# A change to a kernel

A Trainium2 kernel in raw Bass. Each change is traced through the code before it is run; then its result is given, and at the end why.

## The inputs

From the reference program:

~~~python
kernel_name = 'mk_cond_resid_d4_seqx_r4_c012d0'
~~~

The reference program's inputs, by name, type and shape:

~~~text
x: float32 [64, 64, 512]
itok_B_0_15: int32 [64]
itok_B_0_6: int32 [64]
itok_Bx257_0_4111: int32 [64, 257]
itok_B_37_3939: int32 [64]
itok_B_0_7: int32 [64]
fside_8xS_0: float32 [8, 64]
L0_cond_W: float32 [16, 512, 512]
L0_cond_b: float32 [16, 512]
L1_cond_W: float32 [512, 512]
L1_cond_A: float32 [8, 16, 512]
L1_cond_Bm: float32 [8, 512, 16]
L1_cond_scalings: float32 [8]
L2_cond_Wq: float32 [512, 512]
L2_cond_Wk: float32 [256, 512]
L2_cond_Wv: float32 [256, 512]
L2_cond_Wo: float32 [512, 512]
L2_cond_q_norm_scale: float32 [64]
L2_cond_k_norm_scale: float32 [64]
L2_cond_k_blocks: float32 [4112, 4, 16, 64]
L2_cond_v_blocks: float32 [4112, 4, 16, 64]
L3_cond_weights: float32 [8, 64, 64]
~~~

## The kernel

This version passes the check below. Parts that the changes do not touch are left out, as marked.

~~~python
import concourse.bass as bass
from concourse import mybir
from contextlib import ExitStack
F32 = mybir.dt.float32
F32R = mybir.dt.float32r
I32 = mybir.dt.int32
ALU = mybir.AluOpType
ACT = mybir.ActivationFunctionType
AX = mybir.AxisListType
NB, T, D = 64, 64, 512
P = 128
DC = D // P
NP = NB // 2
NE, NA, RANK, NS = 16, 8, 16, 8
H, G, HD = 8, 4, 64
GP = G // 2
BLK, NSLOT, NBLK = 16, 257, 4112
WIN = 256
NK = WIN + T
KVD = 2 * G * HD
WSLOT = (WIN + T) // BLK + 1
NWIN = 254
RUNS = T // BLK + 1
NRUN = NB * RUNS
PREP_STEP = NP - 22
MERGE_PARTS = 4
ROW_STEP = NP - 5
# ... lines 28 to 31 left out
BITS = 9
ROWLEN = NK + 2 ** BITS
def build(nc, a):
    ctx = ExitStack()
    with ctx:
        def sb(name, shape, dt=F32, scope=ctx):
            return scope.enter_context(nc.sbuf_tensor(name, shape, dt))
        def sem(name):
            return ctx.enter_context(nc.semaphore(name))
# ... lines 41 to 43 left out
        writer = nc.dram_tensor("writer", (NBLK, BLK), I32).ap()
        tok_dram = nc.dram_tensor("tok_dram", (NB, RUNS * BLK), F32).ap()
        blk_dram = nc.dram_tensor("blk_dram", (NB, RUNS), F32).ap()
        ident = sb("ident", [P, P])
# ... lines 48 to 50 left out
        gain_in = sb("gain_in", [P, 2, HD])
# ... lines 52 to 56 left out
        scol = sb("scol", [P, 24])
        icol = sb("icol", [P, 16], I32)
        kvl_row = sb("kvl_row", [P, NB], I32)
        ad_row = sb("ad_row", [P, NB], I32)
        fcols = sb("fcols", [P, 12])
        mrow = sb("mrow", [P, RUNS * BLK])
        run_row = sb("run_row", [P, NRUN])
        win_i = sb("win_i", [P, 2, WSLOT], I32)
        win_f = sb("win_f", [P, 2, WSLOT])
        tok1 = sb("tok1", [P, RUNS * BLK])
        tmp1 = sb("tmp1", [P, RUNS * BLK])
# ... lines 68 to 70 left out
        merged = sb("merged", [P, 3, BLK])
        merged2 = sb("merged2", [P, 3, BLK])
        merged_i = sb("merged_i", [P, 3, BLK], I32)
# ... lines 74 to 76 left out
        table_i = sb("table_i", [P, WSLOT, BLK], I32)
        rows = [sb(f"rows{i}", [P, ROWLEN]) for i in range(2)]
        shifted = sb("shifted", [P, ROWLEN])
        bits = sb("bits", [P, BITS])
        none_i = sb("none_i", [P, NBLK * BLK // P], I32)
        ring = sb("ring", [P, 4, DC * D])
        xt = sb("xt", [P, 2, DC, P])
        x_in = sb("x_in", [P, 2, D])
        bias_in = sb("bias_in", [P, 2, D])
        cs = sb("cs", [P, 2, P])
        xb = x_in
        x1 = sb("x1", [P, 2, D])
        xam = sb("xam", [P, 2, P])
        x2 = sb("x2", [P, 2, D])
# ... lines 91 to 97 left out
        q_rot = sb("q_rot", [P, 2, D])
        kv_out = sb("kv_out", [P, 2, KVD])
        q_t = sb("q_t", [P, 2, 2, DC, T])
        stage = sb("stage", [P, DC * (2 * D + KVD)])
        w1_stage = stage[:, 0:DC * D].rearrange("p (c n) -> p c n", c=DC)
        wqkv_stage = stage[:, DC * D:].rearrange("p (c n) -> p c n", c=DC)
        wo_stage = w1_stage
        tok_row = stage[:, 0:NRUN * BLK].rearrange("p (r o) -> p r o", o=BLK)
        with ExitStack() as first:
            w1_hi, w1_lo = (sb(n, [P, DC, D], F32R, first) for n in ("w1_hi", "w1_lo"))
            wqkv_hi, wqkv_lo = (sb(n, [P, DC, D + KVD], F32R, first) for n in ("wqkv_hi", "wqkv_lo"))
            lora_a = sb("lora_a", [P, DC, P], F32, first)
            lora_b = sb("lora_b", [P, D], F32, first)
# ... lines 111 to 113 left out
        wo_hi, wo_lo = (sb(n, [P, DC, D], F32R) for n in ("wo_hi", "wo_lo"))
# ... lines 115 to 123 left out
        pt2 = sb("pt2", [T, 2, 2, P])
        ot_hi, ot_lo = (sb(n, [P, 2, DC, P], F32R) for n in ("ot_hi", "ot_lo"))
        x2_in, x3, x4 = x_in, bias_in, x1
        bd = sb("bd", [P, 2, P])
        sbias = sb("sbias", [P, 2, 1])
        idx_now = sb("idx_now", [P, 4, 5], I32)
        kv = ring[:, :, 0:3 * KVD].rearrange("p s (c n) -> p s c n", c=3)
# ... lines 131 to 144 stand in the diff
        t2_done, qkv_done, t3_done = sem("t2_done"), sem("qkv_done"), sem("t3_done")
        x1_ready, xam_ready, x2_ready = sem("x1_ready"), sem("xam_ready"), sem("x2_ready")
        ss_ready, ab_ready = sem("ss_ready"), sem("ab_ready")
        wo_hi_ready, wo_lo_ready, othi_ready = sem("wo_hi_ready"), sem("wo_lo_ready"), sem("othi_ready")
        w_hi_ready, w1_lo_ready, wqkv_lo_ready = sem("w_hi_ready"), sem("w1_lo_ready"), sem("wqkv_lo_ready")
        x1hi_ready, x1lo_ready, x2hi_ready, x2lo_ready = (sem(n) for n in ("x1hi_ready", "x1lo_ready", "x2hi_ready", "x2lo_ready"))
        x1t_ready, qt_ready, sqv_ready = sem("x1t_ready"), sem("qt_ready"), sem("sqv_ready")
        xb_ready, tab_ready, rms_a, rms_ready = sem("xb_ready"), sem("tab_ready"), sem("rms_a"), sem("rms_ready")
        rot_sum, rot_ready = sem("rot_sum"), sem("rot_ready")
        st_x2 = [sem(f"st_x2{i}") for i in range(2)]
        st_kv = [sem(f"st_kv{i}") for i in range(2)]
        st_q = [sem(f"st_q{i}") for i in range(2)]
        ld_q = [sem(f"ld_q{i}") for i in range(4)]
        ld_pair = [sem(f"ld_pair{i}") for i in range(2)]
        idx_copied = sem("idx_copied")
        g_old = [sem(f"g_old{i}") for i in range(4)]
        g_new = [sem(f"g_new{i}") for i in range(4)]
        s_done, kt_done, pt_done, pv_done = sem("s_done"), sem("kt_done"), sem("pt_done"), sem("pv_done")
        wo_done, l3_done = sem("wo_done"), sem("l3_done")
        mask_ready, sm_ready, recip_ready = sem("mask_ready"), sem("sm_ready"), sem("recip_ready")
        pt_ready, pt2_ready, ot_ready = sem("pt_ready"), sem("pt2_ready"), sem("ot_ready")
        x3_ready, x4_ready = sem("x3_ready"), sem("x4_ready")
# ... lines 167 to 173 stand in the diff
                step(n, n // slots, n % slots)
            with eng.Fori(first // slots, last // slots) as j:
                for s in range(slots):
                    step(j * slots + s, j, s)
            for n in range(last, end):
                step(n, n // slots, n % slots)
        def on(n, lag, count):
            return not isinstance(n, int) or 0 <= n - lag < count
        def wait(eng, semaphore, value):
            if not isinstance(value, int) or value > 0:
                eng.wait_ge(semaphore, value)
        waits_passed = {"pool": sem("pool_waits_passed"), "dve": sem("dve_waits_passed")}
        def wait_alone(eng, name, semaphore, value):
            wait(eng, semaphore, value)
            if not isinstance(value, int):
                eng.sem_inc(waits_passed[name], 1)
        block = ctx.enter_context(nc.Block())
        @block.sync
        def _(sp):
# ... lines 193 to 230 stand in the diff
                if on(k, 3, NP):
                    t = (s + 1) % 2
                    sp.wait_ge(x2_ready, k - 2)
                    sp.dma_start(x2_dram[bass.ds(k - 3, 1)].rearrange("o p d -> (o p) d"), x2[:, t, :]).then_inc(st_x2[t], 16)
                if on(k, 4, NP):
                    sp.wait_ge(rot_ready, k - 3)
                    sp.wait_ge(sqv_ready, k - 3)
                    sp.dma_start(new_rows[bass.ds((k - 4) * P, P), :], kv_out[:, s, :]).then_inc(st_kv[s], 16)
            for k in range(2, 4):
                phase_one(k, k // 2, k % 2)
            sp.dma_start(band[:, :], a["band"]).then_inc(ld_late, 16)
            sp.dma_start(neg_iota[:, :], a["negiota"]).then_inc(ld_late, 16)
            sp.wait_ge(pool_set, 1)
            sp.dma_start(writer.rearrange("n o -> (n o)").rearrange("(p m) -> p m", p=P), none_i[:, :]).then_inc(none_stored, 16)
            sp.wait_ge(cols_i, 1)
            sp.dma_start(tok_dram, tok1[0:NB, :]).then_inc(runs_stored, 16)
# ... lines 247 to 253 stand in the diff
            with sp.Fori(2, NP // 2) as j:
                for s in range(2):
                    phase_one(j * 2 + s, j, s)
            sp.wait_ge(merged_ready, 1)
            sp.dma_start(wo_stage, a["wo"]).then_inc(ld_wo, 16)
# ... lines 259 to 264 left out
            def load_queries(b, s):
                wait(sp, s_done, b * G - 3 * G if not isinstance(b, int) or b >= 4 else 0)
                src = q_dram[bass.ds(b, 1)].rearrange("o p (g m) -> (o p) g m", g=GP)
# ... lines 268 to 272 left out
            def phase_two(b, j, s):
                if on(b, -2, NB):
                    load_queries(b + 2, (s + 2) % 4)
                if s % 2 == 0 and on(b, 6, NB):
                    k, t = (b // 2 if isinstance(b, int) else j * 2 + s // 2) - 3, 1 - s // 2
                    sp.wait_ge(x4_ready, k + 1)
                    sp.dma_start(a["out"][bass.ds(k, 1)].rearrange("o p d -> (o p) d"), x4[:, t, :]).then_inc(st_out[t], 16)
                if s % 2 == 0 and on(b, 2, NB):
                    k, t = (b // 2 if isinstance(b, int) else j * 2 + s // 2) - 1, 1 - s // 2
                    wait(sp, x4_ready, k - 1)
                    sp.dma_start(x2_in[:, t, :], x2_dram[bass.ds(k, 1)].rearrange("o p d -> (o p) d")).then_inc(ld_pair[t], 16)
                    for h in range(2):
                        u = sp.value_load(ids_sb[0:1, 1, bass.ds(k * 2 + h, 1)], min_val=0, max_val=NS - 1)
                        sp.dma_start(bd[T * h:T * h + T, t, T * h:T * h + T],
                                     a["w3"][bass.ds(u, 1)].rearrange("o c d -> (o c) d")).then_inc(ld_pair[t], 16)
                        sp.dma_start(sbias[T * h:T * h + T, t, :],
                                     a["b3"][bass.ds(u, 1)].rearrange("o d n -> (o d) n")).then_inc(ld_pair[t], 16)
# ... lines 290 to 292 left out
                sp.wait_ge(st_kv[t], NP // 2 * 16)
            sp.wait_ge(writer_stored, 48)
            sp.wait_ge(none_stored, 16)
        @block.gpsimd
# ... lines 297 to 306 stand in the diff
                for m in range(3):
                    n = P if m < 2 else NB
                    pool.indirect_dma_start(out=writer, out_offset=bass.IndirectOffsetOnAxis(ap=wr_idx[0:n, m:m + 1], axis=0),
                                            in_=merged_i[0:n, m, :], in_offset=None,
                                            bounds_check=NBLK - 1, oob_is_err=False).then_inc(writer_stored, 16)
            def load_writers(w0, w1):
                pool.wait_ge(writer_stored, 48)
                for w in range(w0, w1):
                    pool.indirect_dma_start(out=table_i[:, w, :], out_offset=None, in_=writer,
                                            in_offset=bass.IndirectOffsetOnAxis(ap=win_i[:, 0, w:w + 1], axis=0)).then_inc(
                                                table_loaded, 16)
# ... lines 318 to 327 stand in the diff
                if on(k, 2, NP):
                    pool.wait_ge(ss_ready, k - 1)
                    nc.gpsimd.tensor_tensor(rms[:, s, :], ss[:, s, :], neg_half[:, :], ALU.pow).then_inc(rms_ready, 1)
                    pool.wait_ge(ab_ready, k - 1)
                    wait(pool, rot_ready, k - 2)
                    nc.gpsimd.tensor_tensor(rot[:, :, :], rot_a[:, :, :], rot_b[:, :, :], ALU.add).then_inc(rot_sum, 1)
# ... lines 334 to 337 left out
                    nc.gpsimd.tensor_tensor(q_rot[:, s, :].rearrange("p (g d) -> p g d", d=HD), rot[:, 0:8, :],
                                            rms[:, s, 0:8].unsqueeze(2).to_broadcast([P, 8, HD]), ALU.mult)
                    nc.gpsimd.tensor_tensor(kv_out[:, s, 0:256].rearrange("p (g d) -> p g d", d=HD), rot[:, 8:12, :],
                                            rms[:, s, 8:12].unsqueeze(2).to_broadcast([P, 4, HD]), ALU.mult).then_inc(rot_ready, 1)
                if on(k, -1, NP):
                    sum_x_bias(k + 1, j + s, 1 - s)
                if on(k, 0, NP):
                    wait(pool, ab_ready, k - 1)
                    nc.gpsimd.tensor_tensor(tab[:, s, :, :, :].rearrange("p w f n -> p w (f n)"),
                                            gains[:, :, :, :].rearrange("p w f n -> p w (f n)"),
                                            cs[:, s, :].unsqueeze(1).to_broadcast([P, 2, P]), ALU.mult).then_inc(tab_ready, 1)
                if isinstance(k, int) and k in SIDE:
                    SIDE[k]()
            sum_x_bias(0, 0, 0)
            pool.wait_ge(gains_ready, 1)
            loop(pool, phase_one, 2, 4, NP + 2, PREP_STEP)
# ... lines 354 to 359 left out
            def gather_old(b, j, s):
                wait_alone(pool, "pool", pv_done, 2 * b - 6 if not isinstance(b, int) or b >= 4 else 0)
                nc.gpsimd.tensor_copy(idx_now[:, s, :], idx[:, bass.ds(b, 1), :].rearrange("p o n -> p (o n)")).then_inc(idx_copied, 1)
                wait_alone(pool, "pool", idx_copied, b + 1)
                for c in range(2):
                    pool.indirect_dma_start(out=kv[:, s, c, :], out_offset=None, in_=a["kvrows"],
                                            in_offset=bass.IndirectOffsetOnAxis(ap=idx_now[:, s, c:c + 1], axis=0)).then_inc(g_old[s], 16)
            def gather_new(b, j, s):
                pool.indirect_dma_start(out=kv[0:T, s, 2, :], out_offset=None, in_=new_rows,
                                        in_offset=bass.IndirectOffsetOnAxis(ap=idx_now[0:T, s, 4:5], axis=0)).then_inc(g_new[s], 16)
                wait_alone(pool, "pool", g_old[s], 32 * (j + 1))
                for c in range(2):
                    pool.indirect_dma_start(out=kv[:, s, c, :], out_offset=None, in_=new_rows,
                                            in_offset=bass.IndirectOffsetOnAxis(ap=idx_now[:, s, 2 + c:3 + c], axis=0),
                                            bounds_check=NB * T - 1, oob_is_err=False).then_inc(g_new[s], 16)
# ... lines 375 to 387 left out
                    phase_two(j * 4 + s, j, s)
        @block.tensor
        def _(pe):
# ... lines 391 to 397 stand in the diff
                    for c in range(DC):
                        for h in range(2):
                            last = nc.tensor.matmul(ps_l0[T * h:T * h + T, :], xt[:, s, c, T * h:T * h + T],
                                                    ring[:, 2 * s + h, c * D:(c + 1) * D], start=(c == 0), stop=(c == DC - 1))
                    last.then_inc(l0_done, 1)
                if on(k, 1, NP):
                    pe.wait_ge(x2_ready, k)
                    wait(pe, x2lo_ready, k - 1)
                    for c in range(DC):
                        last = nc.tensor.transpose(ps_t2[:, c * P:(c + 1) * P], x2[:, r, c * P:(c + 1) * P], ident[:, :])
                    last.then_inc(t2_done, 1)
                if isinstance(k, int) and k == NP:
                    pe.wait_ge(rows_ready, 1)
                    pe.wait_ge(x1hi_ready, NP)
                    for c in range(3):
                        n = P if c < 2 else T
                        last = nc.tensor.transpose(ps_t1[0:n, c * P:(c + 1) * P], rows[1][:, c * P:c * P + n], ident[:, :])
                    last.then_inc(idx_t, 1)
                if on(k, 2, NP):
                    pe.wait_ge(rot_ready, k - 1)
                    wait(pe, qt_ready, k - 2)
                    for c in range(DC):
                        last = nc.tensor.transpose(ps_t3[:, c * P:(c + 1) * P], q_rot[:, s, c * P:(c + 1) * P], ident[:, :])
                    last.then_inc(t3_done, 1)
                if on(k, 0, NP):
# ... lines 423 to 429 stand in the diff
                if on(k, 1, NP):
                    pe.wait_ge(x2hi_ready, k)
# ... lines 432 to 444 stand in the diff
                        for c in range(DC):
                            last = nc.tensor.matmul(ps_out[:, :], x2t_hi[:, c, :], wqkv_lo[:, c, n0:n0 + D], start=False, stop=(c == DC - 1))
                    last.then_inc(qkv_done, 1)
# ... lines 448 to 453 stand in the diff
                    wait(pe, x2_ready, k)
                    if isinstance(k, int) and k == 0:
                        pe.wait_ge(w_hi_ready, 1)
                        pe.wait_ge(w1_lo_ready, 1)
                    pe.wait_ge(x1hi_ready, k + 1)
                    pe.wait_ge(x1lo_ready, k + 1)
                    for x_part, w_part in ((x1t_hi, w1_hi), (x1t_hi, w1_lo), (x1t_lo, w1_hi)):
                        for c in range(DC):
# ... lines 462 to 467 stand in the diff
            pe.wait_ge(x2_ready, NP)
            pe.wait_ge(ab_ready, NP)
            pe.wait_ge(sqv_ready, NP)
            pe.wait_ge(qt_ready, NP)
            pe.wait_ge(ld_late, 2 * 16)
            def transpose_keys(b, j, s, p):
# ... lines 474 to 477 left out
                for c in range(3):
                    n = P if c < 2 else T
                    last = nc.tensor.transpose(ps_kt[:, c * P:c * P + n], kv[0:n, s, c, p * P:(p + 1) * P], ident[0:n, 0:n])
# ... lines 481 to 483 left out
            def phase_two(b, j, s):
                r = (s - 1) % 4
                first_half, second_half = s % 2 == 1 and on(b, 3, NB), s % 2 == 0 and on(b, 4, NB)
                pair = (b // 2 if isinstance(b, int) else j * 2 + s // 2) - (1 if s % 2 else 2)
# ... lines 488 to 496 left out
                def transpose_probs(p):
# ... lines 498 to 500 left out
                    for q in range(2):
                        for c in range(3):
                            n = P if c < 2 else T
                            dst = ps_pt[p][:, (q * 2 + c) * P:(q * 2 + c + 1) * P] if c < 2 else \
                                ps_pt2[0:T, (p * 2 + q) * P:(p * 2 + q + 1) * P]
                            last = nc.tensor.transpose(dst, prob[:, r % 2, 2 * p + q, c * P:c * P + n], ident[:, :])
                    last.then_inc(pt_done, 1)
                def values(p):
# ... lines 509 to 512 left out
                    for c in range(3):
                        n = P if c < 2 else T
# ... lines 515 to 538 left out
                if first_half:
                    pe.wait_ge(ot_ready, 2 * pair + 2)
                    if isinstance(b, int) and b == 3:
# ... lines 542 to 553 left out
                if second_half:
                    pe.wait_ge(x3_ready, pair + 1)
                    pe.wait_ge(ld_pair[pair_s], PAIR_DMAS * 16 * j)
                    nc.tensor.matmul(ps_x[:, :], bd[:, pair_s, :], x3[:, pair_s, :], start=True, stop=True).then_inc(l3_done, 1)
# ... lines 558 to 564 stand in the diff
                if on(k, 1, NP):
                    act.wait_ge(t2_done, k)
                    wait(act, qkv_done, k - 1)
                    nc.scalar.activation(x2t_hi[:, :, :].rearrange("p c t -> p (c t)"), ps_t2[:, :], ACT.Copy).then_inc(x2hi_ready, 1)
                if on(k, 2, NP):
                    act.wait_ge(t3_done, k - 1)
                    wait(act, st_q[s], 16 * j - 16)
                    nc.scalar.activation(q_t[:, s, :, :, :], ps_t3[:, :].rearrange("p (c h t) -> p h c t", c=DC, h=2),
                                         ACT.Copy).then_inc(qt_ready, 1)
                if on(k, 0, NP):
                    act.wait_ge(t1_done, k + 1)
                    wait(act, h_done, k)
# ... lines 577 to 584 stand in the diff
                                  q_t[:, s, :, :, :].rearrange("p h c t -> p h (c t)")).then_inc(st_q[s], 16)
                if on(k, 1, NP):
                    act.wait_ge(qkv_done, k)
                    wait(act, ss_ready, k - 1)
# ... lines 589 to 591 left out
                    nc.scalar.activation(kv_out[:, r, 256:512], ps_kv[:, 256:512], ACT.Copy).then_inc(sqv_ready, 1)
            loop(act, phase_one, 2, 4, NP + 2, NP)
            def copy_keys(b, s, p):
                act.wait_ge(kt_done, 2 * b + p + 1)
                wait(act, s_done, G * b - G if not isinstance(b, int) or b >= 2 else 0)
                nc.scalar.activation(kt[:, s % 2, p, :], ps_kt[:, 0:NK], ACT.Copy).then_inc(kt_ready, 1)
            act.wait_ge(ld_wo, 16)
            act.wait_ge(h_done, NP)
            act.wait_ge(qkv_done, NP)
            nc.scalar.activation(wo_hi[:, :, :], wo_stage, ACT.Copy).then_inc(wo_hi_ready, 1)
            for p in range(GP):
                copy_keys(0, 0, p)
            def phase_two(b, j, s):
# ... lines 605 to 609 left out
                def copy_own(p):
                    act.wait_ge(pt_done, 2 * b - 1 + p)
                    wait(act, pv_done, 2 * b - 3 + p)
                    nc.scalar.activation(pt2[:, p, :, :].rearrange("p q t -> p (q t)"),
                                         ps_pt2[0:T, p * 2 * P:(p + 1) * 2 * P], ACT.Copy).then_inc(pt2_ready, 1)
# ... lines 615 to 628 left out
                if on(b, 1, NB):
                    pair = (b - 1) // 2 if isinstance(b, int) else j * 2 + (s - 1) // 2
# ... lines 631 to 633 left out
                    nc.scalar.activation(ot_hi[:, ((s - 1) % 4) // 2, :, T * h:T * h + T],
                                         ps_o[:, 0:2 * P].rearrange("p (c t) -> p c t", c=2 * GP), ACT.Copy).then_inc(othi_ready, 1)
            loop(act, phase_two, 4, 4, NB + 1, NB - 4)
        @block.vector
        def _(dve):
            chain = [0]
            def link(ins):
                chain[0] += 1
                ins.then_inc(dv, 1)
                dve.wait_ge(dv, chain[0])
# ... lines 644 to 666 stand in the diff
            for w, g in ((0, -1.0 / 16.0), (1, 1.0)):
                for f, half, sign in ((0, 0, 1.0), (1, 1, 1.0), (2, 1, -1.0), (3, 0, 1.0)):
                    link(V.tensor_scalar(gains[:, w, f, :], gain_in[:, w, 32 * half:32 * half + 32], g * sign, None, ALU.mult))
# ... lines 670 to 675 stand in the diff
                V.tensor_copy(scol[:, 5:6], scol[:, 3:4]).then_inc(cols_i, 1)
                for m in range(3):
                    for h in range(2 if m < 2 else 1):
                        link(V.tensor_copy(run_col[T * h:T * h + T, m:m + 1], win_f[T * h:T * h + T, 1, 2 * m + h:2 * m + h + 1]))
            def merge_runs(m, part):
# ... lines 681 to 684 left out
                for o in range(BLK * part // MERGE_PARTS, BLK * (part + 1) // MERGE_PARTS):
                    link(V.tensor_tensor_reduce(later[0:n, :], same[0:n, m, :], tok_row[0:n, :, o], 1.0, 0.0, ALU.mult, ALU.max,
                                                accum_out=merged[0:n, m, o:o + 1]))
                if part == MERGE_PARTS - 1:
                    name_writers(m, n)
            def count_later(m, n):
                link(V.tensor_scalar(same[0:n, m, :], blk_row[0:n, :], run_col[0:n, m:m + 1], None, ALU.is_equal))
                link(V.scalar_tensor_tensor(later[0:n, :], run_row[0:n, :], fcols[0:n, R0 + m:R0 + m + 1], same[0:n, m, :],
                                            ALU.is_gt, ALU.mult, accum_out=cnt[0:n, m:m + 1]))
            def name_writers(m, n):
                link(V.scalar_tensor_tensor(wr_idx[0:n, m:m + 1], cnt[0:n, m:m + 1], 8192.0, run_col[0:n, m:m + 1], ALU.mult, ALU.add))
                link(V.tensor_scalar(merged2[0:n, m, :], merged[0:n, m, :], 0.0, NONE + 1.0, ALU.is_equal, ALU.mult))
                link(V.scalar_tensor_tensor(merged_i[0:n, m, :], merged[0:n, m, :], -1.0, merged2[0:n, m, :], ALU.add, ALU.add))
                if m == 2:
                    V.tensor_copy(scol[:, 6:7], scol[:, 3:4]).then_inc(merged_ready, 1)
            def make_rows():
                link(V.memset(rows[0][:, NEGLEN:], 0.0))
                link(V.tensor_scalar(win_f[:, 0, :], win_f[:, 0, :], float(BLK), None, ALU.mult))
                link(V.tensor_tensor(rows[0][0:NB, WIN:NEGLEN].rearrange("p (w o) -> p w o", o=BLK),
                                     win_f[0:NB, 0, :].unsqueeze(2).to_broadcast([NB, WSLOT, BLK]),
                                     mrow[0:NB, 0:BLK].unsqueeze(1).to_broadcast([NB, WSLOT, BLK]), ALU.add))
                dve.wait_ge(table_loaded, 16 * WSLOT)
                link(V.tensor_copy(rows[0][NB:P, WIN:NEGLEN], table_i[NB:P, :, :].rearrange("p w o -> p (w o)")))
                link(V.tensor_copy(rows[0][:, 0:WIN], rows[0][:, WIN:WIN + 1].to_broadcast([P, WIN])))
            def shift_rows(part):
                for i in range(3 * part, 3 * part + 3):
                    n = BITS - 1 - i
                    size = NK + 2 ** n - 1
                    src, dst = rows[i % 2], rows[(i + 1) % 2]
                    link(V.tensor_tensor(shifted[:, 0:size], src[:, 2 ** n:2 ** n + size], src[:, 0:size], ALU.subtract))
                    link(V.scalar_tensor_tensor(dst[:, 0:size], shifted[:, 0:size], bits[:, n:n + 1], src[:, 0:size], ALU.mult, ALU.add))
                if part == 2:
                    V.tensor_copy(scol[:, 7:8], scol[:, 3:4]).then_inc(rows_ready, 1)
            def take_indices():
                dve.wait_ge(idx_t, 1)
                tview = ps_t1[:, :].rearrange("p (c w b) -> p c w b", c=4, w=2)
                for c, w, col in ((0, 0, 0), (1, 0, 1), (0, 1, 2), (1, 1, 3)):
# ... lines 722 to 728 stand in the diff
                for part in range(MERGE_PARTS):
                    SIDE[PREP_STEP + MERGE_PARTS * m + part] = lambda m=m, part=part: merge_runs(m, part)
            def phase_one(k, j, s):
                r = 1 - s
                if on(k, 0, NP):
# ... lines 734 to 737 left out
                    V.tensor_tensor(x1[:, s, :], ps_l0[:, :], xb[:, s, :], ALU.add).then_inc(x1_ready, 1)
                if on(k, 1, NP):
                    dve.wait_ge(x2hi_ready, k)
                    V.tensor_tensor(x2t_lo[:, :, :].rearrange("p c t -> p (c t)"), ps_t2[:, :],
                                    x2t_hi[:, :, :].rearrange("p c t -> p (c t)").bitcast(F32), ALU.subtract).then_inc(x2lo_ready, 1)
                if on(k, 0, NP):
                    dve.wait_ge(x1t_ready, k + 1)
                    V.tensor_tensor(x1t_lo[:, :, :], x1t[:, :, :], x1t_hi[:, :, :].bitcast(F32), ALU.subtract).then_inc(x1lo_ready, 1)
                if isinstance(k, int) and k in SIDE:
                    SIDE[k]()
                if on(k, 0, NP):
                    dve.wait_ge(la_done, k + 1)
                    wait(dve, h_done, k - 1)
                    V.tensor_tensor(xam[:, s, :].rearrange("p (h t) -> p h t", h=2), ps_la[:, 0:P].rearrange("p (h t) -> p h t", h=2),
                                    lora_mask[:, bass.ds(k * 2, 2)].unsqueeze(2).to_broadcast([P, 2, T]), ALU.mult).then_inc(xam_ready, 1)
                if on(k, 1, NP):
                    dve.wait_ge(sqv_ready, k)
                    wait(dve, rms_ready, k - 2)
                    V.tensor_reduce(ss[:, r, :], sq[:, :, :], AX.X, ALU.add).then_inc(rms_a, 1)
                    dve.wait_ge(rms_a, k)
                    V.tensor_scalar(ss[:, r, :], ss[:, r, :], 1.0 / HD, EPS, ALU.mult, ALU.add).then_inc(ss_ready, 1)
                    dve.wait_ge(tab_ready, k)
                    wait(dve, rot_sum, k - 1)
                    for w, src, g0, n in ((0, ps_q, 0, 8), (1, ps_kv, 8, 4)):
                        u = src[:, 0:n * HD].rearrange("p (g d) -> p g d", d=HD)
                        t = tab[:, r, w, :, :]
                        V.tensor_tensor(rot_a[:, g0:g0 + n, :], u, t[:, 0:2, :].rearrange("p f n -> p (f n)").unsqueeze(1).to_broadcast(
                            [P, n, HD]), ALU.mult)
                        V.tensor_tensor(rot_b[:, g0:g0 + n, 0:32], u[:, :, 32:64], t[:, 2, :].unsqueeze(1).to_broadcast([P, n, 32]), ALU.mult)
                        last = V.tensor_tensor(rot_b[:, g0:g0 + n, 32:64], u[:, :, 0:32], t[:, 3, :].unsqueeze(1).to_broadcast([P, n, 32]),
                                               ALU.mult)
                    last.then_inc(ab_ready, 1)
                if on(k, 0, NP):
                    dve.wait_ge(h_done, k + 1)
# ... lines 772 to 777 stand in the diff
                V.scalar_tensor_tensor(mask[:, s % 2, :], neg_iota[:, :], thr[:, bass.ds(b, 1)], band[:, :],
                                       ALU.add, ALU.max).then_inc(mask_ready, 1)
            dve.wait_ge(ld_late, 2 * 16)
            make_mask(0, 0)
            dve.wait_ge(wo_hi_ready, 1)
            V.tensor_tensor(wo_lo[:, :, :], wo_stage, wo_hi[:, :, :].bitcast(F32), ALU.subtract).then_inc(wo_lo_ready, 1)
            def phase_two(b, j, s):
# ... lines 785 to 788 left out
                def split_outputs():
                    dve.wait_ge(othi_ready, b)
                    h, t = (s - 1) % 2, ((s - 1) % 4) // 2
                    V.tensor_tensor(ot_lo[:, t, :, T * h:T * h + T], ps_o[:, 0:2 * P].rearrange("p (c t) -> p c t", c=2 * GP),
                                    ot_hi[:, t, :, T * h:T * h + T].bitcast(F32), ALU.subtract).then_inc(ot_ready, 1)
                turn = s % 2 == 0 and on(b, 4, NB)
                pair, pair_s = (b // 2 if isinstance(b, int) else j * 2 + s // 2) - 2, s // 2
                def masked(g):
                    dve.wait_ge(s_done, G * b + g + 1)
                    wait_alone(dve, "dve", e_ready, G * b + g - 2 * G + 1)
                    V.tensor_tensor_reduce(sm[:, s % 2, g, :], ps_s[g % 2][:, 0:NK], mask[:, s % 2, :], 1.0, 3.0e38,
                                           ALU.add, ALU.min, accum_out=neg_max[:, s % 2, g:g + 1]).then_inc(sm_ready, 1)
# ... lines 801 to 811 left out
                if on(b, 0, NB):
# ... lines 813 to 816 left out
                    for g in range(G):
                        V.tensor_scalar(prob[:, s % 2, g, :], prob[:, s % 2, g, :], recip[:, s % 2, g:g + 1], None,
                                        ALU.mult).then_inc(prob_ready, 1)
                if turn:
                    dve.wait_ge(wo_done, pair + 1)
                    dve.wait_ge(ld_pair[pair_s], PAIR_DMAS * 16 * j)
                    V.tensor_tensor(x3[:, pair_s, :], ps_x[:, :], x2_in[:, pair_s, :], ALU.add).then_inc(x3_ready, 1)
# ... lines 824 to 827 left out
                if turn:
# ... lines 829 to 831 left out
                    V.scalar_tensor_tensor(x4[:, pair_s, :], ps_x[:, :], sbias[:, pair_s, 0:1], x3[:, pair_s, :],
                                           ALU.add, ALU.add).then_inc(x4_ready, 1)
            loop(dve, phase_two, 4, 8, NB + 3, NB - 4)
def kernel(x, itok_B_0_15, itok_B_0_6, itok_Bx257_0_4111, itok_B_37_3939, itok_B_0_7, fside_8xS_0, L0_cond_W, L0_cond_b,
# ... lines 836 to 844 left out
    padded = np.concatenate([table, np.repeat(table[:, -1:], NWIN + WSLOT - 1 - NSLOT, axis=1)], axis=1)
    windows = np.lib.stride_tricks.sliding_window_view(padded, WSLOT, axis=1)
    wq = np.asarray(L2_cond_Wq).reshape(GP, 2, 2, HD, DC, P).transpose(5, 4, 0, 2, 1, 3)
    wo = np.asarray(L2_cond_Wo).reshape(D, GP, 2, 2, HD).transpose(2, 4, 1, 3, 0)
    kvrows = np.concatenate([np.asarray(t).transpose(0, 2, 1, 3).reshape(NBLK * BLK, G * HD)
                             for t in (L2_cond_k_blocks, L2_cond_v_blocks)], axis=1)
    arrays = {
        "x": A(x.reshape(NP, P, D)),
        "xt": A(x.reshape(NP, P, P, DC).transpose(0, 2, 3, 1)),
        "ids": A(ids),
        "kvl": A(np.asarray(itok_B_37_3939)),
        "adapter": A(np.asarray(itok_B_0_6)),
        "windows": A(windows.reshape(NB * NWIN, WSLOT)),
        "scal": A(np.repeat(np.asarray(L1_cond_scalings), RANK)[:, None]),
        "qn": A(np.asarray(L2_cond_q_norm_scale)),
        "kn": A(np.asarray(L2_cond_k_norm_scale)),
        "w0": A(np.asarray(L0_cond_W).reshape(NE, P, DC * D)),
        "b0": A(np.asarray(L0_cond_b)),
        "w1": A(np.asarray(L1_cond_W).reshape(D, DC, P).transpose(2, 1, 0)),
# ... lines 864 to 876 left out
    fcols = np.zeros((P, 12), np.float32)
# ... lines 878 to 900 left out
~~~

## The check

Each version is built for the chip and then run in the instruction-level simulator with its race detector on. The run must end, and the outputs must be finite and agree with the reference within bounds. A version can fail by a data race, a semaphore race, a deadlock, NaN or inf, wrong values, a read of memory that it has not written, or a refusal by the build. The simulator fills memory that was never written with NaN and refuses most reads of bytes that still belong to an earlier tile. The race detector takes semaphore waits and drains, with what follows from them, as order. Queue order serves between TensorE's matmuls and transposes, except in the row-tile case below; on another engine it does not order a compute instruction's write after an earlier compute instruction's read, whatever the distance. It also counts as data races, when nothing orders them, two engines on one PSUM bank and 32-partition quadrant, reads included; two matmuls from different row tiles of one tiling mode into one bank and quadrant; and two Pool instructions in which different Q7 cores both read or both write the same 16 partitions, the cores being counted from each operand's start partition. A wait on an engine's compute instruction covers its earlier compute instructions. Most reads of SBUF or PSUM bytes last written under another tensor's name are refused, padding included.

## Change 1, to the kernel above

~~~diff
--- before.py
+++ after.py
@@ -131,14 +131,15 @@
         ps = [ctx.enter_context(nc.psum_tensor(f"ps{i}", [P, 512], F32)) for i in range(8)]
         ps_l0, ps_t2, ps_t3, ps_t1, ps_q, ps_kv, ps_la, ps_l1 = ps
         ps_s, ps_kt, ps_pt, ps_pt2, ps_o, ps_x = ps[0:2], ps[2], ps[3:5], ps[5], ps[6], ps[7]
-        ld_ids, ld_small, ld_w1, ld_wqkv, ld_late, ld_wo = (sem(n) for n in (
-            "ld_ids", "ld_small", "ld_w1", "ld_wqkv", "ld_late", "ld_wo"))
+        ld_ids, ld_small, ld_ident, ld_la, ld_w1, ld_lb, ld_wq, ld_wkv, ld_late, ld_wo = (sem(n) for n in (
+            "ld_ids", "ld_small", "ld_ident", "ld_la", "ld_w1", "ld_lb", "ld_wq", "ld_wkv", "ld_late", "ld_wo"))
         cols_i, win_idx_ready, win_loaded = sem("cols_i"), sem("win_idx_ready"), sem("win_loaded")
         dv = sem("dv")
         pool_set, gains_ready = sem("pool_set"), sem("gains_ready")
         runs_stored, runs_loaded, none_stored = sem("runs_stored"), sem("runs_loaded"), sem("none_stored")
         merged_ready, writer_stored, table_loaded = sem("merged_ready"), sem("writer_stored"), sem("table_loaded")
         rows_ready, idx_t, idx_ready = sem("rows_ready"), sem("idx_t"), sem("idx_ready")
+        ld_xt = [sem(f"ld_xt{i}") for i in range(2)]
         ld_in = [sem(f"ld_in{i}") for i in range(2)]
         ld_w0 = [sem(f"ld_w0{i}") for i in range(4)]
         l0_done, t1_done, la_done, h_done = sem("l0_done"), sem("t1_done"), sem("la_done"), sem("h_done")
@@ -167,7 +168,7 @@
         e_ready, kt_ready, prob_ready = sem("e_ready"), sem("kt_ready"), sem("prob_ready")
         st_out = [sem(f"st_out{i}") for i in range(2)]
         SMALL_DMAS = 10
-        IN_DMAS = 6
+        IN_DMAS = 5
         PAIR_DMAS = 5
         def loop(eng, step, slots, first, end, last):
             for n in range(first):
@@ -193,38 +194,25 @@
             sp.dma_start(ids_sb[:, :, :], a["ids"]).then_inc(ld_ids, 16)
             for h in range(2):
                 sp.dma_start(icol[T * h:T * h + T, 0:1], a["kvl"].rearrange("(b o) -> b o", o=1)).then_inc(ld_small, 16)
-            sp.dma_start(fcols[:, :], a["fcols"]).then_inc(ld_small, 16)
-            sp.dma_start(mrow[:, :], a["mrow"]).then_inc(ld_small, 16)
-            sp.dma_start(run_row[:, :], a["runrow"]).then_inc(ld_small, 16)
-            sp.dma_start(kvl_row[:, :], a["kvl"].partition_broadcast(P)).then_inc(ld_small, 16)
-            sp.dma_start(ad_row[:, :], a["adapter"].partition_broadcast(P)).then_inc(ld_small, 16)
-            sp.dma_start(scol[:, 0:1], a["scal"]).then_inc(ld_small, 16)
-            sp.dma_start(gain_in[:, 0, :], a["qn"].partition_broadcast(P)).then_inc(ld_small, 16)
-            sp.dma_start(gain_in[:, 1, :], a["kn"].partition_broadcast(P)).then_inc(ld_small, 16)
             sp.wait_ge(ld_ids, 16)
             def load_in(k, j, s):
                 wait(sp, l0_done, k - 1)
                 wait(sp, x1_ready, k - 1)
                 wait(sp, tab_ready, k - 1)
-                sp.dma_start(xt[:, s, :, :], a["xt"][bass.ds(k, 1)].rearrange("o p c t -> (o p) c t")).then_inc(ld_in[s], 16)
-                sp.dma_start(x_in[:, s, :], a["x"][bass.ds(k, 1)].rearrange("o p d -> (o p) d")).then_inc(ld_in[s], 16)
+                if on(k, 2, NP):
+                    sp.dma_start(xt[:, s, :, :], a["xt"][bass.ds(k, 1)].rearrange("o p c t -> (o p) c t")).then_inc(ld_xt[s], 16)
+                    sp.dma_start(x_in[:, s, :], a["x"][bass.ds(k, 1)].rearrange("o p d -> (o p) d")).then_inc(ld_in[s], 16)
                 for h in range(2):
                     e = sp.value_load(ids_sb[0:1, 0, bass.ds(k * 2 + h, 1)], min_val=0, max_val=NE - 1)
                     sp.dma_start(ring[:, 2 * s + h, :], a["w0"][bass.ds(e, 1)].rearrange("o p n -> (o p) n")).then_inc(
                         ld_w0[2 * s + h], 16)
                     sp.dma_start(bias_in[T * h:T * h + T, s, :], a["b0"][bass.ds(e, 1)].rearrange(
                         "o d -> (o d)").partition_broadcast(T)).then_inc(ld_in[s], 16)
+                for h in range(2):
                     p0 = sp.value_load(ids_sb[0:1, 2, bass.ds(k * 2 + h, 1)], min_val=0, max_val=NSLOT * BLK - T)
                     sp.dma_start(cs[T * h:T * h + T, s, :], a["rope"][bass.ds(p0, T), :]).then_inc(ld_in[s], 16)
             load_in(0, 0, 0)
-            sp.dma_start(ident[:, :], a["ident"]).then_inc(ld_w1, 16)
-            sp.dma_start(lora_a[:, :, :], a["la"]).then_inc(ld_w1, 16)
-            sp.dma_start(w1_stage, a["w1"]).then_inc(ld_w1, 16)
-            sp.dma_start(lora_b[:, :], a["lb"]).then_inc(ld_w1, 16)
             load_in(1, 0, 1)
-            sp.dma_start(wqkv_stage[:, :, 0:D], a["wq"]).then_inc(ld_wqkv, 16)
-            sp.dma_start(wqkv_stage[:, :, D:D + 256], a["wk"]).then_inc(ld_wqkv, 16)
-            sp.dma_start(wqkv_stage[:, :, D + 256:], a["wv"]).then_inc(ld_wqkv, 16)
             def phase_one(k, j, s):
                 if on(k, 0, NP):
                     load_in(k, j, s)
@@ -247,7 +235,7 @@
             sp.dma_start(blk_dram, win_f[0:NB, 1, 0:RUNS]).then_inc(runs_stored, 16)
             sp.wait_ge(runs_stored, 32)
             sp.wait_ge(w1_lo_ready, 1)
-            sp.wait_ge(wqkv_lo_ready, 1)
+            sp.wait_ge(wqkv_lo_ready, 2)
             sp.dma_start(tok_row.rearrange("p r o -> p (r o)"), tok_dram.rearrange("b n -> (b n)").partition_broadcast(P)).then_inc(
                 runs_loaded, 16)
             sp.dma_start(blk_row[:, :], blk_dram.rearrange("b n -> (b n)").partition_broadcast(P)).then_inc(runs_loaded, 16)
@@ -297,10 +285,6 @@
         def _(pool):
             nc.gpsimd.memset(none_i[:, :], NONE).then_inc(pool_set, 1)
             nc.gpsimd.memset(neg_half[:, :], -0.5).then_inc(pool_set, 1)
-            pool.wait_ge(win_idx_ready, 1)
-            for w in range(2):
-                pool.indirect_dma_start(out=win_i[:, w, :], out_offset=None, in_=a["windows"],
-                                        in_offset=bass.IndirectOffsetOnAxis(ap=icol[:, 4 + w:5 + w], axis=0)).then_inc(win_loaded, 16)
             def store_writers():
                 pool.wait_ge(none_stored, 16)
                 pool.wait_ge(merged_ready, 1)
@@ -318,10 +302,12 @@
             def sum_x_bias(k, j, s):
                 pool.wait_ge(ld_in[s], IN_DMAS * 16 * (j + 1))
                 nc.gpsimd.tensor_tensor(xb[:, s, :], x_in[:, s, :], bias_in[:, s, :], ALU.add).then_inc(xb_ready, 1)
-            def split_wqkv():
-                pool.wait_ge(w_hi_ready, 2)
-                nc.gpsimd.tensor_tensor(wqkv_lo[:, :, :], wqkv_stage, wqkv_hi[:, :, :].bitcast(F32), ALU.subtract).then_inc(wqkv_lo_ready, 1)
-            SIDE = {0: split_wqkv, PREP_STEP + 3 * MERGE_PARTS: store_writers}
+            def load_windows():
+                pool.wait_ge(win_idx_ready, 1)
+                for w in range(2):
+                    pool.indirect_dma_start(out=win_i[:, w, :], out_offset=None, in_=a["windows"],
+                                            in_offset=bass.IndirectOffsetOnAxis(ap=icol[:, 4 + w:5 + w], axis=0)).then_inc(win_loaded, 16)
+            SIDE = {1: load_windows, PREP_STEP + 3 * MERGE_PARTS: store_writers}
             for n in range(3):
                 SIDE[PREP_STEP + 3 * MERGE_PARTS + 1 + n] = lambda n=n: load_writers(7 * n, 7 * n + 7)
             def phase_one(k, j, s):
@@ -391,7 +377,7 @@
             def phase_one(k, j, s):
                 r = 1 - s
                 if on(k, 0, NP):
-                    pe.wait_ge(ld_in[s], IN_DMAS * 16 * (j + 1))
+                    pe.wait_ge(ld_xt[s], 16 * (j + 1))
                     pe.wait_ge(ld_w0[2 * s], 16 * (j + 1))
                     pe.wait_ge(ld_w0[2 * s + 1], 16 * (j + 1))
                     wait(pe, x1_ready, k)
@@ -423,7 +409,7 @@
                     pe.wait_ge(x1_ready, k + 1)
                     wait(pe, x1hi_ready, k)
                     if isinstance(k, int) and k == 0:
-                        pe.wait_ge(ld_w1, 4 * 16)
+                        pe.wait_ge(ld_ident, 16)
                     for c in range(DC):
                         last = nc.tensor.transpose(ps_t1[:, c * P:(c + 1) * P], x1[:, s, c * P:(c + 1) * P], ident[:, :])
                     last.then_inc(t1_done, 1)
@@ -432,13 +418,13 @@
                     wait(pe, ab_ready, k - 1)
                     wait(pe, sqv_ready, k - 1)
                     if isinstance(k, int) and k == 1:
-                        pe.wait_ge(w_hi_ready, 2)
+                        pe.wait_ge(w_hi_ready, 3)
                     for ps_out, n0 in ((ps_q, 0), (ps_kv, D)):
                         for c in range(DC):
                             nc.tensor.matmul(ps_out[:, :], x2t_hi[:, c, :], wqkv_hi[:, c, n0:n0 + D], start=(c == 0), stop=False)
                     pe.wait_ge(x2lo_ready, k)
                     if isinstance(k, int) and k == 1:
-                        pe.wait_ge(wqkv_lo_ready, 1)
+                        pe.wait_ge(wqkv_lo_ready, 2)
                     for ps_out, n0 in ((ps_q, 0), (ps_kv, D)):
                         for c in range(DC):
                             nc.tensor.matmul(ps_out[:, :], x2t_lo[:, c, :], wqkv_hi[:, c, n0:n0 + D], start=False, stop=False)
@@ -448,6 +434,8 @@
                 if on(k, 0, NP):
                     pe.wait_ge(x1t_ready, k + 1)
                     wait(pe, xam_ready, k)
+                    if isinstance(k, int) and k == 0:
+                        pe.wait_ge(ld_la, 16)
                     for c in range(DC):
                         last = nc.tensor.matmul(ps_la[:, 0:P], lora_a[:, c, :], x1t[:, c, :], start=(c == 0), stop=(c == DC - 1))
                     last.then_inc(la_done, 1)
@@ -462,6 +450,8 @@
                             nc.tensor.matmul(ps_l1[:, :], x_part[:, c, :], w_part[:, c, :],
                                              start=(c == 0 and x_part is x1t_hi and w_part is w1_hi), stop=False)
                     pe.wait_ge(xam_ready, k + 1)
+                    if isinstance(k, int) and k == 0:
+                        pe.wait_ge(ld_lb, 16)
                     nc.tensor.matmul(ps_l1[:, :], xam[:, s, :], lora_b[:, :], start=False, stop=True).then_inc(h_done, 1)
             loop(pe, phase_one, 2, 4, NP + 2, NP)
             pe.wait_ge(idx_ready, 1)
@@ -558,7 +548,26 @@
             loop(pe, phase_two, 4, 4, NB + 3, NB - 4)
         @block.scalar
         def _(act):
-            act.wait_ge(ld_w1, 4 * 16)
+            act.dma_start(xt[:, 0, :, :], a["xt"][0]).then_inc(ld_xt[0], 16)
+            act.dma_start(fcols[:, :], a["fcols"]).then_inc(ld_small, 16)
+            act.dma_start(mrow[:, :], a["mrow"]).then_inc(ld_small, 16)
+            act.dma_start(run_row[:, :], a["runrow"]).then_inc(ld_small, 16)
+            act.dma_start(kvl_row[:, :], a["kvl"].partition_broadcast(P)).then_inc(ld_small, 16)
+            act.dma_start(ad_row[:, :], a["adapter"].partition_broadcast(P)).then_inc(ld_small, 16)
+            act.dma_start(scol[:, 0:1], a["scal"]).then_inc(ld_small, 16)
+            act.dma_start(gain_in[:, 0, :], a["qn"].partition_broadcast(P)).then_inc(ld_small, 16)
+            act.dma_start(gain_in[:, 1, :], a["kn"].partition_broadcast(P)).then_inc(ld_small, 16)
+            act.dma_start(x_in[:, 0, :], a["x"][0]).then_inc(ld_in[0], 16)
+            act.dma_start(ident[:, :], a["ident"]).then_inc(ld_ident, 16)
+            act.dma_start(w1_stage, a["w1"]).then_inc(ld_w1, 16)
+            act.dma_start(lora_a[:, :, :], a["la"]).then_inc(ld_la, 16)
+            act.dma_start(lora_b[:, :], a["lb"]).then_inc(ld_lb, 16)
+            act.dma_start(xt[:, 1, :, :], a["xt"][1]).then_inc(ld_xt[1], 16)
+            act.dma_start(x_in[:, 1, :], a["x"][1]).then_inc(ld_in[1], 16)
+            act.dma_start(wqkv_stage[:, :, 0:D], a["wq"]).then_inc(ld_wq, 16)
+            act.dma_start(wqkv_stage[:, :, D:D + 256], a["wk"]).then_inc(ld_wkv, 16)
+            act.dma_start(wqkv_stage[:, :, D + 256:], a["wv"]).then_inc(ld_wkv, 16)
+            act.wait_ge(ld_w1, 16)
             nc.scalar.activation(w1_hi[:, :, :], w1_stage, ACT.Copy).then_inc(w_hi_ready, 1)
             def phase_one(k, j, s):
                 r = 1 - s
@@ -577,8 +586,10 @@
                     nc.scalar.activation(x1t_hi[:, :, :].rearrange("p c t -> p (c t)"), ps_t1[:, :], ACT.Copy).then_inc(x1hi_ready, 1)
                     nc.scalar.activation(x1t[:, :, :].rearrange("p c t -> p (c t)"), ps_t1[:, :], ACT.Copy).then_inc(x1t_ready, 1)
                 if isinstance(k, int) and k == 0:
-                    act.wait_ge(ld_wqkv, 3 * 16)
-                    nc.scalar.activation(wqkv_hi[:, :, :], wqkv_stage, ACT.Copy).then_inc(w_hi_ready, 1)
+                    act.wait_ge(ld_wq, 16)
+                    nc.scalar.activation(wqkv_hi[:, :, 0:D], wqkv_stage[:, :, 0:D], ACT.Copy).then_inc(w_hi_ready, 1)
+                    act.wait_ge(ld_wkv, 2 * 16)
+                    nc.scalar.activation(wqkv_hi[:, :, D:], wqkv_stage[:, :, D:], ACT.Copy).then_inc(w_hi_ready, 1)
                 if on(k, 2, NP):
                     act.wait_ge(qt_ready, k - 1)
                     act.dma_start(q_dram[bass.ds(k * 2 - 4, 2)].rearrange("h p n -> p h n"),
@@ -644,23 +655,6 @@
             V = nc.vector
             BCOL, ACOL, BROW, R0 = 0, 1, 2, 3
             dve.wait_ge(ld_small, SMALL_DMAS * 16)
-            link(V.tensor_scalar(icol[:, 1:2], icol[:, 0:1], BLK - 1, None, ALU.bitwise_and))
-            link(V.tensor_scalar(icol[:, 2:3], icol[:, 0:1], float(WIN), 0.0, ALU.subtract, ALU.max))
-            link(V.tensor_scalar(icol[:, 3:4], icol[:, 2:3], 4, None, ALU.logical_shift_right))
-            link(V.tensor_scalar(icol[:, 6:7], icol[:, 0:1], 4, None, ALU.logical_shift_right))
-            link(V.tensor_tensor(icol[:, 4:5], icol[:, 3:4], fcols[:, BROW:BROW + 1], ALU.add))
-            V.tensor_tensor(icol[:, 5:6], icol[:, 6:7], fcols[:, BROW:BROW + 1], ALU.add).then_inc(win_idx_ready, 1)
-            link(V.tensor_scalar(scol[:, 1:2], icol[:, 0:1], float(WIN), None, ALU.is_ge))
-            link(V.tensor_tensor(scol[:, 2:3], scol[:, 1:2], icol[:, 1:2], ALU.mult))
-            link(V.scalar_tensor_tensor(icol[:, 7:8], icol[:, 0:1], float(WIN), scol[:, 2:3], ALU.min, ALU.add))
-            for n in range(BITS):
-                link(V.tensor_scalar(icol[:, 8:9], icol[:, 7:8], n, 1, ALU.logical_shift_right, ALU.bitwise_and))
-                link(V.tensor_copy(bits[:, n:n + 1], icol[:, 8:9]))
-            link(V.tensor_copy(scol[:, 3:4], icol[:, 1:2]))
-            link(V.tensor_scalar(tmp1[:, :], mrow[:, :], scol[:, 3:4], None, ALU.subtract))
-            link(V.tensor_scalar(tok1[:, :], tmp1[:, :], fcols[:, BCOL:BCOL + 1], None, ALU.add))
-            link(V.scalar_tensor_tensor(tok1[:, :], tmp1[:, :], 0.0, tok1[:, :], ALU.is_ge, ALU.mult))
-            link(V.scalar_tensor_tensor(tok1[:, :], tmp1[:, :], float(T - 1), tok1[:, :], ALU.is_le, ALU.mult))
             link(V.tensor_scalar(lora_mask[:, :], ad_row[:, :], fcols[:, ACOL:ACOL + 1], scol[:, 0:1], ALU.is_equal, ALU.mult))
             link(V.tensor_scalar(thr[:, :], kvl_row[:, :], -BIG, BIG * WIN, ALU.mult, ALU.add))
             link(V.tensor_scalar(gain_in[:, :, :], gain_in[:, :, :], 1.0, None, ALU.add))
@@ -670,6 +664,29 @@
             V.tensor_copy(scol[:, 4:5], scol[:, 3:4]).then_inc(gains_ready, 1)
             dve.wait_ge(w_hi_ready, 1)
             V.tensor_tensor(w1_lo[:, :, :], w1_stage, w1_hi[:, :, :].bitcast(F32), ALU.subtract).then_inc(w1_lo_ready, 1)
+            def name_windows():
+                link(V.tensor_scalar(icol[:, 1:2], icol[:, 0:1], BLK - 1, None, ALU.bitwise_and))
+                link(V.tensor_scalar(icol[:, 2:3], icol[:, 0:1], float(WIN), 0.0, ALU.subtract, ALU.max))
+                link(V.tensor_scalar(icol[:, 3:4], icol[:, 2:3], 4, None, ALU.logical_shift_right))
+                link(V.tensor_scalar(icol[:, 6:7], icol[:, 0:1], 4, None, ALU.logical_shift_right))
+                link(V.tensor_tensor(icol[:, 4:5], icol[:, 3:4], fcols[:, BROW:BROW + 1], ALU.add))
+                V.tensor_tensor(icol[:, 5:6], icol[:, 6:7], fcols[:, BROW:BROW + 1], ALU.add).then_inc(win_idx_ready, 1)
+                link(V.tensor_scalar(scol[:, 1:2], icol[:, 0:1], float(WIN), None, ALU.is_ge))
+                link(V.tensor_tensor(scol[:, 2:3], scol[:, 1:2], icol[:, 1:2], ALU.mult))
+                link(V.scalar_tensor_tensor(icol[:, 7:8], icol[:, 0:1], float(WIN), scol[:, 2:3], ALU.min, ALU.add))
+                for n in range(BITS):
+                    link(V.tensor_scalar(icol[:, 8:9], icol[:, 7:8], n, 1, ALU.logical_shift_right, ALU.bitwise_and))
+                    link(V.tensor_copy(bits[:, n:n + 1], icol[:, 8:9]))
+                link(V.tensor_copy(scol[:, 3:4], icol[:, 1:2]))
+                link(V.tensor_scalar(tmp1[:, :], mrow[:, :], scol[:, 3:4], None, ALU.subtract))
+                link(V.tensor_scalar(tok1[:, :], tmp1[:, :], fcols[:, BCOL:BCOL + 1], None, ALU.add))
+                link(V.scalar_tensor_tensor(tok1[:, :], tmp1[:, :], 0.0, tok1[:, :], ALU.is_ge, ALU.mult))
+                link(V.scalar_tensor_tensor(tok1[:, :], tmp1[:, :], float(T - 1), tok1[:, :], ALU.is_le, ALU.mult))
+            def split_wqkv():
+                for i in range(2):
+                    dve.wait_ge(w_hi_ready, 2 + i)
+                    V.tensor_tensor(wqkv_lo[:, :, i * D:(i + 1) * D], wqkv_stage[:, :, i * D:(i + 1) * D],
+                                    wqkv_hi[:, :, i * D:(i + 1) * D].bitcast(F32), ALU.subtract).then_inc(wqkv_lo_ready, 1)
             def take_tables():
                 dve.wait_ge(win_loaded, 32)
                 link(V.tensor_copy(win_f[:, :, :], win_i[:, :, :]))
@@ -722,7 +739,7 @@
                     V.tensor_copy(idx[:, :, col], tview[:, c, w, :])
                 V.memset(idx[T:P, :, 4], 0)
                 V.tensor_copy(idx[0:T, :, 4], tview[0:T, 2, 1, :]).then_inc(idx_ready, 1)
-            SIDE = {2: take_tables, ROW_STEP: make_rows, NP: take_indices}
+            SIDE = {1: split_wqkv, 2: take_tables, ROW_STEP: make_rows, NP: take_indices}
             for part in range(3):
                 SIDE[ROW_STEP + 1 + part] = lambda part=part: shift_rows(part)
             for m in range(3):
@@ -772,6 +789,8 @@
                     wait(dve, t2_done, k - 1)
                     wait(dve, st_x2[s], 16 * j)
                     V.tensor_tensor(x2[:, s, :], ps_l1[:, :], x1[:, s, :], ALU.add).then_inc(x2_ready, 1)
+                if isinstance(k, int) and k == 0:
+                    name_windows()
             loop(dve, phase_one, 2, 4, NP + 2, PREP_STEP)
             def make_mask(b, s):
                 wait(dve, sm_ready, G * b - G)
~~~

### Trace

1. The hunks, in order.
- Semaphores: `ld_ident, ld_la, ld_lb, ld_wq, ld_wkv` and `ld_xt[2]` are added; `ld_wqkv` goes.
- `IN_DMAS` goes from 6 to 5.
- Sync: eight small loads and the ident, lora, w1 and wqkv loads leave. `xt` and `x_in` load here only under `on(k, 2, NP)`, and the `cs` loads get their own loop.
- Sync, before the `tok_row` load: `wqkv_lo_ready` is awaited at 2.
- Pool: the window gathers move into `load_windows`, SIDE step 1; `split_wqkv` leaves.
- PE: the first matmul waits on `ld_xt`; new waits on `ld_ident`, `ld_la`, `ld_lb`; `w_hi_ready` at 3 and `wqkv_lo_ready` at 2.
- Scalar: issues the moved loads and splits `wqkv_hi` into two copies.
- Vector: the `icol`/`scol`/`bits`/`tok1` block moves into `name_windows`, called at the end of step 0; `split_wqkv` becomes SIDE step 1.

2. Do the input counts fit? For k=0, Sync issues two bias and two `cs` loads on `ld_in[0]`, and Scalar one `x_in`: 5*16 = 80, which `IN_DMAS * 16 * (j + 1)` gives at j=0. `on(0,2,NP)` and `on(1,2,NP)` are false, so nothing is loaded twice. For k=2 all five come from Sync, reaching 160; a middle trip at j=8 ends at 720; k=33 at j=16 ends at 1360. `ld_xt[s]` gains 16 a trip against `16 * (j + 1)`. The counts agree.

3. Can the increments of k=2 meet the wait of k=0? Sync first runs `wait(sp, tab_ready, k - 1)`, value 1. The Pool instruction behind that follows `pool.wait_ge(ld_in[s], ...)` for step 0 in `sum_x_bias`. For `ld_xt[0]`, `l0_done` at 1 follows PE's wait at 16. Both refills of slot 0 are therefore ordered after the wait they could disturb, although two queues feed `ld_in[0]`.

4. Does `ld_small` still reach `SMALL_DMAS * 16` = 160? Sync issues two `icol` loads; Scalar issues `fcols`, `mrow`, `run_row`, `kvl_row`, `ad_row`, `scol[:, 0:1]` and two `gain_in` loads. Ten in all, and only the full sum releases Vector. The Trainium skill's page on DMA says that only the full increment means the data has landed, and the full sum is what is awaited.

5. Weights. Scalar waits `ld_w1` 16 for one load, then `ld_wq` 16, then `ld_wkv` 32 for two loads. `w_hi_ready` becomes 1, 2, 3. Vector's `split_wqkv` waits 2 and 3, with columns 0:512 and 512:1024 of D+KVD = 1024. PE waits 3, then `wqkv_lo_ready` 2. The `tok_row` load over `stage` (64*5*16 = 5120 of 6144 columns) follows `w1_lo_ready` 1 and `wqkv_lo_ready` 2, which in turn follow Scalar's reads through `w_hi_ready`. Nothing reads `stage` beneath that overwrite.

6. PE's new waits: `ident` is first used in the step 0 transpose, after `ld_ident` 16; `lora_a` after `ld_la` 16; `lora_b` after `ld_lb` 16. Each semaphore has one load of one buffer. These operands are covered.

7. Could the moved work form a cycle? At step 1 Vector's `split_wqkv` needs Scalar's step 0 copies, which need only `t1_done` 1 and loads. PE at step 1 issues its `ps_t1` transposes ahead of the QKV matmuls, so `x1t_lo` for step 1, ahead of the SIDE call, can complete. PE's QKV group then gets its `wqkv_lo_ready`. Pool's `load_windows` at the end of step 1 needs `win_idx_ready` from the end of Vector's step 0; Vector's `take_tables` at step 2 needs `win_loaded` 32 from it. Sync reaches `cols_i` after `load_in(3)`, which needs `tab_ready` 2, issued by Pool ahead of `load_windows`. No circle shows.

8. What did the moved Vector block write that something kept earlier now reads? It wrote `icol` columns 1 to 8, `scol` columns 1 to 3, `bits`, `tmp1`, `tok1`. The lines left in front are `lora_mask` (reads `ad_row`, `fcols`, `scol[:, 0:1]`, loaded), `thr` (reads `kvl_row`, loaded), `gain_in`, and the `gains` loop. Then comes `V.tensor_copy(scol[:, 4:5], scol[:, 3:4]).then_inc(gains_ready, 1)`.

9. Who writes `scol[:, 3:4]` before that copy? The load is `scol[:, 0:1]`, column 0 only. Pool's opening memsets are `none_i` and `neg_half`. The only printed write of column 3 is `link(V.tensor_copy(scol[:, 3:4], icol[:, 1:2]))`, formerly ahead of the copy and now inside `name_windows`. That function is called `if isinstance(k, int) and k == 0`, after `x2_ready` of step 0. On Vector's own instruction stream the reader is issued first, before `dve.wait_ge(w_hi_ready, 1)`. The stretch from `dve.wait_ge(ld_small, ...)` to the copy is printed in full, and no other engine's printed opening touches the column. The copy therefore reads 128 words that nothing has written.

10. Could the order be the other way on some schedule? Step 0 needs `xb_ready`-fed sums and `tab`, and Pool's loop stands behind `pool.wait_ge(gains_ready, 1)`, which this very copy raises; in any case Vector issues the copy first. The value only lands in `scol[:, 4:5]`, a token column whose number no printed line uses, so wrong outputs need not follow; the read itself is what is refused.

11. Is the later write of column 3 a race with that read? Every `link` in `name_windows` ahead of it waits on `dv`, and a wait on Vector's instruction covers its earlier ones, the copy included. The later readers, `scol[:, 5:6]` and onward, come at step 2 or later, after the write. Only the first reader is stranded.

12. Weighing: counts, slot refills, the weight splits and the waiting order hold. The stranded read of `scol[:, 3:4]` is certain on every schedule and comes in Vector's preamble, before any output. The forecast is a refusal for reading never-written memory; the NaN filling would otherwise sit only in the token column.

Verdict before the run: it reads memory that it has not written, or goes out of bounds (chance of passing: 4 in 100).

### Result

The version read memory that it had not written, or went out of bounds.

~~~text
RuntimeError: Attempt to read data for sbuf tensor scol (id: 16) accessed memory that's uninitialized
~~~

## Trying a fix

Step 9 found this fault. The message's `scol` is the source `scol[:, 3:4]` of the copy that raises `gains_ready`; its writer now stands in `name_windows`, later on Vector. The token copy needs a written source, and `scol[:, 0:1]` is loaded under `ld_small` 160. The id 16 adds nothing.

~~~diff
--- before.py
+++ after.py
@@ -662,5 +662,5 @@
                 for f, half, sign in ((0, 0, 1.0), (1, 1, 1.0), (2, 1, -1.0), (3, 0, 1.0)):
                     link(V.tensor_scalar(gains[:, w, f, :], gain_in[:, w, 32 * half:32 * half + 32], g * sign, None, ALU.mult))
-            V.tensor_copy(scol[:, 4:5], scol[:, 3:4]).then_inc(gains_ready, 1)
+            V.tensor_copy(scol[:, 4:5], scol[:, 0:1]).then_inc(gains_ready, 1)
             dve.wait_ge(w_hi_ready, 1)
             V.tensor_tensor(w1_lo[:, :, :], w1_stage, w1_hi[:, :, :].bitcast(F32), ALU.subtract).then_inc(w1_lo_ready, 1)
~~~

Column 0 is written by the `scal` load before Vector passes 160, so the copy reads written words and still raises `gains_ready` behind the linked gains. No count or size changes. The other printed token copies, into columns 5, 6 and 7, run at step 2 or later, after `name_windows`. The remaining risk is a second fault in the moved loads or the later steps, which the early stop hid; the printed waits show none. Chance of passing: 90 in 100.

The patched version passed the check.

The pass confirms that the marker copy's source was the only thing the check refused: the copy now reads loaded words, and `gains_ready` rises at the same place. It does not show that a chip would have gone wrong before, and the patched version was not run on one. The patch removes the refused read and nothing more. No printed line reads `scol[:, 4:5]`, so by the printed lines the program computes the same as before, and the patch only quiets the check. It adds no wait and gives up no part of the change. Moving the copy behind `name_windows` would make Pool's loop, which needs `gains_ready` to start, wait for Vector's step 0.

## Why change 1 failed

The rule comes from the check: most reads of bytes that nothing has written are refused, this Vector copy's among them, even where the value is never used. In the passing kernel the write of column 3 stood earlier in Vector's preamble, and its `link` waited on `dv` before the marker copy was issued.

On a chip the copy would move stale bytes into `scol[:, 4:5]`, which no printed line reads, and `gains_ready` would still rise (not run).

The trace in hindsight. The forecast was right, by the right cause. Steps 8 and 9 decided it: the stranded marker copy and the search for a writer of column 3.

Three remarks are false, and none bears on the verdict. Step 2 says "k=33 at j=16 ends at 1360", but `load_in` is called in `phase_one` only under `on(k, 0, NP)` with NP = 32, so the last load is k=31 at j=15 and the count ends at 80*16 = 1280. Step 10 says that step 0 needs `tab`, but Vector's wait on `tab_ready` stands under `on(k, 1, NP)`, so it first comes at step 1; the step's conclusion rests on Vector's issue order alone. Step 11 says that the later readers of column 3 come at step 2 or later, but the subtraction into `tmp1` reads `scol[:, 3:4]` inside `name_windows`, at the end of step 0; it stands behind the linked write, so it too reads written words.

The patched version alters the marker copy alone and passes, which bears out the conclusion of steps 2 to 7 that the counts, the splits and the waiting order hold.

To carry over. When a block of setup writes is moved later in an engine's stream, list every column it wrote and look for readers left in the old place, including marker copies that exist only to raise a semaphore.
